# A change to a kernel

A Trainium2 kernel in Tile for eight cores. Each change is traced through the code before it is run; then its result is given, and at the end why.

## The inputs

From the reference program:

~~~python
kernel_name = 'mk_hybrid_d1_jaxref_r8_d49a73'
~~~

The reference program's inputs, by name, type and shape, before any split over the cores:

~~~text
L0_attn_a_x: bfloat16 [1, 1024, 256]
L0_attn_a_Wq: bfloat16 [256, 256]
L0_attn_a_bq: bfloat16 [256]
L0_attn_a_Bq: bfloat16 [16, 256]
L0_attn_a_Aq: bfloat16 [256, 16]
L0_attn_a_Wk: bfloat16 [256, 256]
L0_attn_a_bk: bfloat16 [256]
L0_attn_a_Bk: bfloat16 [16, 256]
L0_attn_a_Ak: bfloat16 [256, 16]
L0_attn_a_Wv: bfloat16 [256, 256]
L0_attn_a_bv: bfloat16 [256]
L0_attn_a_Bv: bfloat16 [16, 256]
L0_attn_a_Av: bfloat16 [256, 16]
L0_attn_a_Wo: bfloat16 [256, 256]
L0_attn_a_bo: bfloat16 [256]
L0_attn_a_Bo: bfloat16 [16, 256]
L0_attn_a_Ao: bfloat16 [256, 16]
L0_attn_b_Wqkv: bfloat16 [256, 16, 48]
L0_attn_b_bqkv: bfloat16 [16, 48]
L0_attn_b_Wout: bfloat16 [16, 16, 256]
L0_attn_b_bout: bfloat16 [256]
L0_ffn_w1: bfloat16 [1024, 256]
L0_ffn_b1: bfloat16 [1024]
L0_ffn_w2: bfloat16 [256, 1024]
L0_ffn_b2: bfloat16 [256]
~~~

## The kernel

This version passes the check below.

~~~python
from concourse import mybir
import concourse.bass as bass
from concourse.masks import make_identity
F32 = mybir.dt.float32
BF = mybir.dt.bfloat16
H16 = mybir.dt.float16
AF = mybir.ActivationFunctionType
ALU = mybir.AluOpType
AX = mybir.AxisListType
ET = mybir.EngineType
ALL = [list(range(8))]
C8 = ("core_a", "core_b", "hbm")
EXPSET = "natural_log_exp_and_others"
def input_shard_spec():
    spec = {f"L0_attn_a_W{n}": (C8, None) for n in "qkv"}
    spec |= {f"L0_attn_a_A{n}": (C8, None) for n in "qkv"}
    spec |= {f"L0_attn_a_b{n}": (C8,) for n in "qkv"}
    spec["L0_ffn_w1"] = (C8, None)
    spec["L0_ffn_w2"] = (None, C8)
    return spec
def kernel(tc, ins, outs):
    with tc.sbuf_pool(name="sb", bufs=1) as sb, tc.sbuf_pool(name="wk", bufs=2) as wk, tc.psum_pool(name="ps", bufs=1) as ps:
        body(tc, ins, outs, sb, wk, ps)
def body(tc, ins, outs, sb, wk, ps):
    nc = tc.nc
    out = outs[0]
    x = ins["L0_attn_a_x"][0]
    a = lambda k: ins["L0_attn_a_" + k]
    b = lambda k: ins["L0_attn_b_" + k]
    f = lambda k: ins["L0_ffn_" + k]
    S_ = lambda shape, dt=F32, nm="S": ps.tile(shape, dt, tag="S", bufs=2, name=nm)
    U_ = lambda shape, dt=F32, nm="U": ps.tile(shape, dt, tag="U", bufs=3, name=nm)
    V_ = lambda shape, dt=F32, nm="V": ps.tile(shape, dt, tag="V", bufs=1, name=nm)
    PE, ACT, DVE, POOL = nc.tensor, nc.scalar, nc.vector, nc.gpsimd
    xs = [sb.tile([128, k, 256], BF, name=f"x{c}") for c, k in enumerate((2, 2, 4))]
    xtile = lambda n: xs[min(n // 2, 2)][:, n % 2 if n < 4 else n - 4]
    astk = sb.tile([96, 48], BF, name="astk")
    wstk = sb.tile([96, 256], BF, name="wstk")
    bstk = sb.tile([48, 256], BF, name="bstk")
    bqk = sb.tile([128, 2], BF, name="bqk")
    bv1 = sb.tile([128, 32], BF, name="bv1")
    w1s = sb.tile([128, 256], BF, name="w1s")
    w2s = sb.tile([128, 2, 128], BF, name="w2s")
    wof = sb.tile([128, 2, 256], BF, name="wof")
    bof = sb.tile([128, 256], BF, name="bof")
    aos = sb.tile([128, 2, 16], BF, name="aos")
    b1r = sb.tile([128, 128], BF, name="b1r")
    br = sb.tile([128, 256], BF, name="br")
    bvr = sb.tile([128, 128], BF, name="bvr")
    wv = sb.tile([128, 2, 16, 16], BF, name="wv")
    wout = sb.tile([128, 2, 256], BF, name="wout")
    xo = sb.tile([128, 256], BF, name="xo")
    idb = sb.tile([128, 128], BF, name="idb")
    xv = x.rearrange("(p n) d -> p n d", n=8)
    sem = {k: tc.alloc_semaphore("ld_" + k) for k in ("w", "a", "b", "x0", "x1", "x2", "f", "o", "m")}
    sched = tc.manual_schedule(engines={ET.PE, ET.Activation, ET.DVE, ET.Pool})
    with sched:
        DVE.memset(astk[:], 0.0)
        warm = sb.tile([128, 512], H16, name="warm")
        DVE.memset(warm[:], 0.0)
        DVE.memset(b1r[:], 0.0)
        DVE.memset(br[:], 0.0)
        DVE.memset(bof[:], 0.0)
        DVE.memset(bvr[:], 0.0)
        DVE.memset(bqk[:], 0.0)
        for r in (32, 96):
            DVE.memset(bqk[r : r + 1, 1:2], 1.0)
        with tc.tile_critical(name="loads", done={
            (sem["w"], 96): [wstk, bstk], (sem["a"], 48): [astk], (sem["b"], 80): [bqk, bv1],
            (sem["x0"], 16): [xs[0]], (sem["x1"], 16): [xs[1]], (sem["x2"], 16): [xs[2]],
            (sem["f"], 32): [w1s, w2s], (sem["o"], 48): [wof, bof, aos],
            (sem["m"], 16 * 8): [b1r, br, bvr, wv, wout],
        }):
            sy = nc.sync
            def ldx(c):
                sy.dma_start(out=xs[c][:], in_=xv[:, 2 * c : 2 * c + (2, 2, 4)[c], :]).then_inc(sem[f"x{c}"], 16)
            for i, n in enumerate("qkv"):
                POOL.dma_start(out=astk[32 * i : 32 * i + 32, 16 * i : 16 * i + 16], in_=a("A" + n)[:, :]).then_inc(sem["a"], 16)
            for c in range(3):
                ldx(c)
            for i, n in enumerate("qkv"):
                sy.dma_start(out=wstk[32 * i : 32 * i + 32, :], in_=a("W" + n)[:, :]).then_inc(sem["w"], 16)
            for i, n in enumerate("qkv"):
                sy.dma_start(out=bstk[16 * i : 16 * i + 16, :], in_=a("B" + n)[:, :]).then_inc(sem["w"], 16)
            for i, v in enumerate((a("bq"), a("bk"))):
                for h in range(2):
                    sy.dma_start(out=bqk[64 * h : 64 * h + 16, i : i + 1], in_=v[16 * h : 16 * h + 16].unsqueeze(1)).then_inc(sem["b"], 16)
            sy.dma_start(out=bv1[:], in_=a("bv")[:].unsqueeze(0).broadcast_to([128, 32])).then_inc(sem["b"], 16)
            sy.dma_start(out=w1s[:], in_=f("w1")[:, :]).then_inc(sem["f"], 16)
            sy.dma_start(out=w2s[:], in_=f("w2").rearrange("(m p) f -> p m f", p=128)).then_inc(sem["f"], 16)
            sy.dma_start(out=wof[:], in_=a("Wo").rearrange("(m p) f -> p m f", p=128)).then_inc(sem["o"], 16)
            sy.dma_start(out=bof[0:16, :], in_=a("Bo")[:, :]).then_inc(sem["o"], 16)
            sy.dma_start(out=aos[:], in_=a("Ao").rearrange("(m p) f -> p m f", p=128)).then_inc(sem["o"], 16)
            for m in range(2):
                sy.dma_start(out=wv[:, m], in_=b("Wqkv")[128 * m : 128 * m + 128, :, 32:48]).then_inc(sem["m"], 16)
            sy.dma_start(out=wout[:], in_=b("Wout").rearrange("(m h) d o -> (h d) m o", m=2)).then_inc(sem["m"], 16)
            sy.dma_start(out=b1r[0:8, :], in_=f("b1")[:].rearrange("(r f) -> r f", r=8)).then_inc(sem["m"], 16)
            for i, v in enumerate((a("bo"), f("b2"), b("bout"))):
                sy.dma_start(out=br[i : i + 1, :], in_=v[:].unsqueeze(0)).then_inc(sem["m"], 16)
            sy.dma_start(out=bvr[0:16, 0:16], in_=b("bqkv")[:, 32:48]).then_inc(sem["m"], 16)
        make_identity(nc, idb[:])
        ACT.preload_act_table_set(EXPSET)
        wt = sb.tile([128, 2, 6, 64], H16, name="wt")
        DVE.memset(wt[:], 0.0)
        mxb = sb.tile([128, 9, 128], H16, name="mxb")
        DVE.memset(mxb[:], 0.0)
        va = sb.tile([128, 8, 34], H16, name="va")
        for col in (0, 33):
            DVE.memset(va[:, :, col : col + 1], 1.0)
        def busy(k, bank=U_, rows=128):
            dm = bank([128, 512], F32, "dm")
            for _ in range(k):
                PE.matmul(dm[:], warm[0:rows, 0:128], warm[0:rows, :], start=True, stop=True)
        busy(8)
        epsb = sb.tile([128, 1], F32, name="epsb")
        DVE.memset(epsb[:], 1e-5)
        neg1 = sb.tile([128, 2, 1], F32, name="neg1")
        DVE.memset(neg1[:], -1.0)
        mone = sb.tile([128, 1], H16, name="mone")
        DVE.memset(mone[:], -1.0)
        ones = sb.tile([128, 128], H16, name="ones")
        POOL.memset(ones[:], 1.0)
        cneg = sb.tile([128, 128], H16, name="cneg")
        POOL.memset(cneg[:], -1.0 / 256.0)
        onesf = sb.tile([128, 128], F32, name="onesf")
        POOL.memset(onesf[:], 1.0 / 262144.0)
        idh = sb.tile([128, 128], H16, name="idh")
        ACT.copy(idh[:], idb[:])
        idf = sb.tile([128, 128], F32, name="idf")
        ids = sb.tile([96, 96], BF, name="ids")
        ACT.copy(ids[:], idb[0:96, 0:96])
        ACT.mul(ids[0:32, :], idb[0:32, 0:96], 0.25)
        v0 = V_([128, 512], F32, "v0")
        at_ps, wt_ps, cm_ps = v0[0:48, 0:96], v0[:, 96:288].rearrange("p (m c) -> p m c", m=2), v0[:, 288:384]
        at = sb.tile([48, 96], H16, name="at")
        wtr = sb.tile([128, 2, 96], H16, name="wtr")
        def wt1():
            PE.matmul(at_ps, astk[:], ids[:], start=True, stop=True)
            ACT.mul(at[:], at_ps, 0.5)
        def wt2():
            for m in range(2):
                PE.matmul(wt_ps[:, m], wstk[:, 128 * m : 128 * m + 128], ids[:], start=True, stop=False)
                PE.matmul(wt_ps[:, m], bstk[:, 128 * m : 128 * m + 128], at[:], start=False, stop=True)
            ACT.copy(wtr[:], wt_ps)
        def wt3():
            for m in range(2):
                PE.matmul(cm_ps, cneg[:], wtr[:, m, :], start=(m == 0), stop=(m == 1))
            g6 = lambda ap: ap.rearrange("p m (g k) -> p m g k", k=16)
            DVE.tensor_tensor(wt[:, :, :, 0:16], g6(wtr[:]), g6(cm_ps.unsqueeze(1).broadcast_to([128, 2, 96])), ALU.add)
            POOL.tensor_scalar(bqf[:, 0:1], bqk[:, 0:1], 0.25, None, ALU.mult)
            POOL.tensor_copy(bqf[:, 1:2], bqk[:, 1:2])
        bqf = sb.tile([128, 2], F32, name="bqf")
        xT = sb.tile([128, 2, 8, 128], H16, name="xT")
        dg = sb.tile([128, 8, 128], H16, name="dg")
        QT = sb.tile([128, 8, 128], H16, name="QT")
        KT = sb.tile([128, 8, 128], H16, name="KT")
        QaT = sb.tile([128, 8, 128], H16, name="QaT")
        mv = sb.tile([128, 8, 2], F32, name="mv")
        rs = sb.tile([128, 8], F32, name="rs")
        lnv = sb.tile([128, 8], F32, name="lnv")
        def stats(c):
            sts = [wk.tile([128, 6], F32, name="st", tag="st", bufs=4) for _ in range(2)]
            for j in range(2):
                n = 2 * c + j
                DVE.bn_stats(sts[j][:], xtile(n))
            for j in range(2):
                DVE.bn_aggr(mv[:, 2 * c + j, :], sts[j][:])
        def rstd(h):
            sl = slice(4 * h, 4 * h + 4)
            ACT.activation(lnv[:, sl], mv[:, sl, 1], AF.Ln, bias=epsb[:])
            ACT.activation(rs[:, sl], lnv[:, sl], AF.Exp, scale=-0.5)
        def diag(n, act):
            if act:
                ACT.activation(dg[:, n, :], idh[:], AF.Copy, scale=rs[:, n : n + 1])
            else:
                DVE.tensor_scalar(dg[:, n, :], idh[:], rs[:, n : n + 1], None, ALU.mult)
        def xTp(c):
            xp = U_([128, 2, 2, 128], F32, "xp")
            for j in range(2):
                n = 2 * c + j
                for m in range(2):
                    PE.matmul(xp[:, m, j], xtile(n)[:, 128 * m : 128 * m + 128], dg[:, n, :], start=True, stop=True)
            return xp
        def xTe(c, xp):
            ACT.copy(xT[:, :, 2 * c : 2 * c + 2], xp[:])
        def proj(bank, i, lo, hi):
            pr = bank([128, hi - lo, 128], F32, "pr")
            for m in range(2):
                PE.matmul(pr[:], wt[:, m, 2 * i : 2 * i + 2], xT[:, m, lo:hi], start=(m == 0), stop=(m == 1))
            return pr
        def proje(pr, i, lo, hi, act):
            dst = (QT, KT)[i][:, lo:hi]
            if act:
                ACT.activation(dst, pr[:], AF.Identity, bias=bqf[:, i : i + 1])
            else:
                DVE.tensor_scalar(dst, pr[:], bqf[:, i : i + 1], None, ALU.add)
        def vproj():
            v_ps = V_([128, 8, 32], F32, "v_ps")
            for n in range(8):
                for m in range(2):
                    PE.matmul(v_ps[:, n], xT[:, m, n], wt[:, m, 4:6, 0:16], start=(m == 0), stop=(m == 1))
            yield
            vt = sb.tile([128, 8, 32], F32, name="vt")
            ACT.copy(vt[:], v_ps[:])
            POOL.tensor_add(va[:, :, 1:33], vt[:], bv1[:].unsqueeze(1).broadcast_to([128, 8, 32]))
            yield
        aoT = sb.tile([128, 256], BF, name="aoT")
        POOL.memset(aoT[:], 0.0)
        def w_wo1():
            ao_ps = V_([16, 2, 128], F32, "ao_ps")
            for m in range(2):
                PE.matmul(ao_ps[:, m], aos[:, m, :], idb[:], start=True, stop=True)
            return ao_ps
        def w_wo1e(ao_ps):
            DVE.tensor_scalar(aoT[0:16, :], ao_ps[:].rearrange("p a b -> p (a b)"), 0.5, None, ALU.mult)
        def w_wo2():
            wo_ps = S_([128, 2, 256], F32, "wo_ps")
            for i in range(2):
                PE.matmul(wo_ps[:, i, :], bof[:, 128 * i : 128 * i + 128], aoT[:], start=(i == 0), stop=False)
            for i in range(2):
                for m in range(2):
                    PE.matmul(wo_ps[:, i, 128 * m : 128 * m + 128], wof[:, m, 128 * i : 128 * i + 128], idb[:], start=False, stop=(i == 1 and m == 1))
            DVE.tensor_copy(wom[:], wo_ps[:])
        stats(0)
        stats(1)
        rstd(0)
        wt1()
        busy(1)
        diag(0, True)
        diag(1, True)
        wt2()
        busy(2)
        x0 = xTp(0)
        stats(2)
        stats(3)
        diag(2, False)
        diag(3, False)
        rstd(1)
        diag(4, False)
        diag(5, False)
        wt3()
        x1 = xTp(1)
        busy(2, V_)
        xTe(0, x0)
        xTe(1, x1)
        diag(6, False)
        diag(7, False)
        x2 = xTp(2)
        x3 = xTp(3)
        k0 = proj(S_, 1, 0, 4)
        proje(k0, 1, 0, 4, False)
        xTe(2, x2)
        k1 = proj(U_, 1, 4, 6)
        xTe(3, x3)
        q0 = proj(S_, 0, 0, 2)
        k2 = proj(U_, 1, 6, 8)
        ao_ps = w_wo1()
        proje(k1, 1, 4, 6, True)
        proje(q0, 0, 0, 2, False)
        w_wo1e(ao_ps)
        proje(k2, 1, 6, 8, True)
        pid = nc.scalar.partition_id()
        nc.scalar.dma_start(out=xo[:], in_=xv[:, bass.ds(pid, 1), :].rearrange("p o d -> p (o d)"))
        obuf = sb.tile([128, 8, 34], F32, name="obuf")
        on = sb.tile([128, 8, 2, 16], H16, name="on")
        pts = {}
        hd = lambda h: slice(64 * h, 64 * h + 64)
        def S(n, h):
            s = S_([128, 1024], F32, "s")
            for c in range(2):
                PE.matmul(s[:, 512 * c : 512 * c + 512], QT[hd(h), n, :], KT[hd(h), 4 * c : 4 * c + 4, :], start=True, stop=True)
                yield
            i = 8 + n if h and n == 0 else n
            DVE.tensor_reduce(mxb[:, i, 64 * h + 32 : 64 * h + 33], s[:], AX.X, ALU.max, negate=True)
            yield
        def tr(n, h=None, fill=0):
            qa = U_([128, 512], F32, "qa")
            for _ in range(fill):
                PE.matmul(qa[:], warm[:, 0:128], warm[:], start=True, stop=True)
            PE.matmul(qa[:, 0:128], idh[:], QT[:, n, :], start=True, stop=False)
            PE.matmul(qa[:, 0:128], mxb[:, 8 + n if h else n, :], idh[:], start=False, stop=True)
            rows = slice(0, 128) if h is None else hd(h)
            ACT.copy(QaT[rows, n, :], qa[rows, 0:128])
        def ST(n, u):
            h, c = UNITS[n][u]
            s2 = U_([128, 4, 128], F32, "s2")
            for k in range(4):
                PE.matmul(s2[:, k, :], KT[hd(h), 4 * c + k, :], QaT[hd(h), n, :], start=True, stop=True)
            pts[n, u] = s2
        H0, H1 = ((0, 0), (0, 1)), ((1, 0), (1, 1))
        UNITS = [H0 + H1] + [H1 + H0] * 7
        def both(*gens):
            for _ in zip(*gens):
                pass
        def EX(n, u):
            pt = wk.tile([128, 4, 128], H16, name="pt", tag="pt", bufs=14)
            ACT.activation(pt[:], pts[n, u][:], AF.Exp)
            pts[n, u] = pt
        last = {}
        def O_(n):
            return last[n] if n >= 6 else v1[:, n % 2, 0:34]
        def PV(n, us):
            for u in us:
                h, c = UNITS[n][u]
                for k in range(4):
                    PE.matmul(O_(n)[:, 17 * h : 17 * h + 17], pts[n, u][:, k, :], va[:, 4 * c + k, 17 * h : 17 * h + 17], start=(u == 0 and k == 0), stop=(u == 3 and k == 3))
        def fin(n):
            r = wk.tile([128, 2, 1], F32, name="r", tag="r")
            if n < 5:
                ACT.copy(obuf[:, n], O_(n))
                POOL.tensor_tensor(r[:], obuf[:, n, 0:34:33].unsqueeze(2), neg1[:], ALU.pow)
                POOL.tensor_mul(on[:, n], obuf[:, n, 1:33].rearrange("p (h d) -> p h d", h=2), r[:].broadcast_to([128, 2, 16]))
            else:
                DVE.reciprocal(r[:], O_(n)[:, 0:34:33].unsqueeze(2))
                DVE.tensor_mul(on[:, n], O_(n)[:, 1:33].rearrange("p (h d) -> p h d", h=2), r[:].broadcast_to([128, 2, 16]))
        ssum = sb.tile([128, 2], F32, name="ssum")
        ssall = sb.tile([128, 8, 2], F32, name="ssall")
        wom = sb.tile([128, 2, 256], H16, name="wom")
        tern = sb.tile([128, 2, 256], BF, name="tern")
        wmine = sb.tile([128, 2, 256], BF, name="wmine")
        wall = sb.tile([128, 8, 512], BF, name="wall")
        so = sb.tile([128, 256], H16, name="so")
        mB = sb.tile([128, 2, 256], H16, name="mB")
        bvT = sb.tile([16, 128], H16, name="bvT")
        wabs = sb.tile([128, 2, 256], BF, name="wabs")
        def w_abs():
            for i, w in ((0, w1s[:]), (1, w2s[:].rearrange("p a b -> p (a b)"))):
                POOL.tensor_scalar(wabs[:, i, :], w, 0.0, 2.0, ALU.max, ALU.mult)
        def w_sums():
            ss_ps = U_([128, 2], F32, "ss_ps")
            for i, w in ((0, w1s[:]), (1, w2s[:].rearrange("p a b -> p (a b)"))):
                for m in range(2):
                    sl = slice(128 * m, 128 * m + 128)
                    PE.matmul(ss_ps[:, i : i + 1], wabs[:, i, sl], ones[:, 0:1], start=(m == 0), stop=False)
                    PE.matmul(ss_ps[:, i : i + 1], w[:, sl], mone[:], start=False, stop=(m == 1))
            yield
            ACT.copy(ssum[:], ss_ps[:])
            with tc.collective(replica_groups=ALL, shared_outs=[ssall[:]], sems=1) as cc:
                (recv,) = cc.sems
                cc.remote_dma_broadcast_einops(ssall[:], ssum[:], remote_sem=recv, repeat="R p f -> S p R f")
                cc.wait_inc(recv, 16, acquire=[ssall[:]])
            yield
        def w_tern1():
            t_ps = U_([128, 16], F32, "t_ps")
            PE.matmul(t_ps[:], onesf[:], ssall[:].rearrange("p r t -> p (r t)"), start=True, stop=True)
            t8 = sb.tile([128, 8, 2], F32, name="t8")
            ACT.copy(t8[:].rearrange("p r t -> p (r t)"), t_ps[:])
            t4 = sb.tile([128, 4, 2], F32, name="t4")
            POOL.tensor_add(t4[:], t8[:, 0:4], t8[:, 4:8])
            t2 = sb.tile([128, 2, 2], F32, name="t2")
            POOL.tensor_add(t2[:], t4[:, 0:2], t4[:, 2:4])
            t1 = sb.tile([128, 2], F32, name="t1")
            POOL.tensor_add(t1[:], t2[:, 0], t2[:, 1])
            th = sb.tile([128, 2], F32, name="th")
            POOL.tensor_scalar(th[:], t1[:], 1e-8, 0.5, ALU.max, ALU.mult)
            nth = sb.tile([128, 2], F32, name="nth")
            POOL.tensor_scalar(nth[:], th[:], -1.0, None, ALU.mult)
            for i, w in ((0, w1s[:]), (1, w2s[:].rearrange("p a b -> p (a b)"))):
                g1 = wk.tile([128, 256], BF, name="g1", tag="g1")
                POOL.tensor_scalar(g1[:], w, th[:, i : i + 1], None, ALU.is_gt)
                g2 = wk.tile([128, 256], BF, name="g2", tag="g2")
                POOL.tensor_scalar(g2[:], w, nth[:, i : i + 1], None, ALU.is_lt)
                POOL.tensor_tensor(tern[:, i, :], g1[:], g2[:], ALU.subtract)
        def w_tern2():
            tp = S_([128, 2, 256], F32, "tp")
            for i in range(2):
                for m in range(2):
                    PE.matmul(tp[:, i, 128 * m : 128 * m + 128], tern[:, i, 128 * m : 128 * m + 128], idb[:], start=True, stop=True)
            DVE.tensor_copy(wmine[:], tp[:])
            with tc.collective(replica_groups=ALL, shared_outs=[wall[:]], sems=1) as cc:
                (recv,) = cc.sems
                cc.remote_dma_broadcast_einops(wall[:], wmine[:].rearrange("p a b -> p (a b)"), remote_sem=recv, repeat="R p f -> S p R f")
                cc.wait_inc(recv, 16, acquire=[wall[:]])
        sv = sb.tile([128, 2, 128], H16, name="sv")
        sel = sb.tile([128, 128], BF, name="sel")
        def w_sel():
            l4 = sb.tile([128, 4, 16], BF, name="l4")
            l2 = sb.tile([128, 2, 16], BF, name="l2")
            i8 = idb[:].rearrange("p (h d) -> p h d", d=16)
            POOL.tensor_add(l4[:], i8[:, 0:4], i8[:, 4:8])
            POOL.tensor_add(l2[:], l4[:, 0:2], l4[:, 2:4])
            POOL.memset(sel[:], 0.0)
            POOL.memset(sv[:], 0.0)
            POOL.tensor_add(sel[:, 0:16], l2[:, 0], l2[:, 1])
            POOL.tensor_copy(idf[:], idb[:])
        def w_b1():
            s8 = sb.tile([128, 2, 8, 16], F32, name="s8")
            s4 = sb.tile([128, 2, 4, 16], F32, name="s4")
            s2_ = sb.tile([128, 2, 2, 16], F32, name="s2_")
            POOL.tensor_add(s8[:], wv[:, :, 0:8], wv[:, :, 8:16])
            POOL.tensor_add(s4[:], s8[:, :, 0:4], s8[:, :, 4:8])
            POOL.tensor_add(s2_[:], s4[:, :, 0:2], s4[:, :, 2:4])
            POOL.tensor_add(sv[:, :, 0:16], s2_[:, :, 0], s2_[:, :, 1])
        svT = sb.tile([128, 384], H16, name="svT")
        def w_b2():
            so_ps = S_([128, 256], F32, "so_ps")
            for m in range(2):
                PE.matmul(so_ps[:], sel[:], wout[:, m, :], start=(m == 0), stop=(m == 1))
            DVE.tensor_copy(so[:], so_ps[:])
        def w_b3():
            bb = S_([128, 3, 128], F32, "bb")
            for m in range(2):
                PE.matmul(bb[:, m], sv[:, m], idh[:], start=True, stop=True)
            PE.matmul(bb[:, 2], bvr[:], ones[:], start=True, stop=True)
            DVE.tensor_copy(svT[:], bb[:].rearrange("p a b -> p (a b)"))
        def w_b4(m_ps):
            for m in range(2):
                PE.matmul(m_ps[:, m], svT[:, 128 * m : 128 * m + 128], so[:], start=True, stop=True)
            ACT.copy(mB[:], m_ps[:])
        def open_X(i):
            X = S_([128, 256], F32, "X")
            PE.matmul(X[:], idh[:, i : i + 1].broadcast_to([128, 128]), br[:], start=True, stop=False)
            return X
        def open_h():
            hp = [U_([128, 4, 128], F32, "hp") for _ in range(2)]
            for c in range(2):
                PE.matmul(hp[c][:], b1r[:], idh[:, 4 * c : 4 * c + 4].unsqueeze(2).broadcast_to([128, 4, 128]), start=True, stop=False)
            return hp
        w_sel()
        w_abs()
        both(S(0, 0), S(0, 1))
        q1 = proj(U_, 0, 2, 6)
        proje(q1, 0, 2, 6, True)
        q2 = proj(U_, 0, 6, 8)
        proje(q2, 0, 6, 8, True)
        ws = w_sums()
        next(ws)
        def unit(n, u):
            ST(n, u)
            EX(n, u)
        vp = vproj()
        next(vp)
        tr(0, 0)
        next(ws)
        next(vp)
        v1 = V_([128, 4, 128], F32, "v1")
        w_b1()
        both(S(1, 0))
        unit(0, 0)
        tr(0, 1, 1)
        s1 = S(1, 1)
        next(s1)
        unit(0, 1)
        next(s1), next(s1)
        unit(0, 2)
        s0 = S(2, 0)
        next(s0)
        ST(0, 3)
        next(s0), next(s0)
        EX(0, 3)
        w_tern1()
        tr(1, fill=1)
        both(S(2, 1))
        for n in range(1, 8):
            s0, s1 = (S(n + 2, 0), S(n + 2, 1)) if n < 6 else (iter(range(3)), iter(range(3)))
            unit(n, 0)
            next(s0)
            for _ in range(3 if n == 7 else 0):
                PE.matmul(v1[:, 2:4], warm[:, 0:128], warm[:, 0:256], start=True, stop=True)
            unit(n, 1)
            next(s0), next(s0)
            if n in (1, 2):
                tr(n + 1, fill=1)
            ST(n, 2)
            if n == 6:
                w_b2()
                tr(7)
                w_b3()
            EX(n, 2)
            if n == 7:
                PV(5, range(4))
                fin(5)
            next(s1)
            ST(n, 3)
            next(s1), next(s1)
            if 2 < n < 6:
                tr(n + 1)
            EX(n, 3)
            if n < 6:
                PV(n - 1, range(4))
                fin(n - 1)
            if n == 7:
                last[6] = S_([128, 34], F32, "o6")[:]
                PV(6, range(4))
                fin(6)
                last[7] = U_([128, 34], F32, "o7")[:]
            if n == 4:
                w_tern2()
        PV(7, range(4))
        fin(7)
        X = open_X(0)
        PE.matmul(X[:], idb[:], xo[:], start=False, stop=False)
        w_wo2()
        m_ps = U_([128, 2, 256], F32, "m_ps")
        w_b4(m_ps)
        OR = sb.tile([128, 8, 32], H16, name="OR")
        with tc.collective(replica_groups=ALL, shared_outs=[OR[:]], sems=1) as cc:
            (recv,) = cc.sems
            cc.remote_dma_broadcast_einops(OR[:], on[:].rearrange("p n h d -> p n (h d)"), remote_sem=recv, rearrange="R p S f -> S p R f")
            cc.wait_inc(recv, 16, acquire=[OR[:]])
        tpo = V_([128, 2, 128], H16, "tpo")
        ORf = OR[:].rearrange("p r c -> p (r c)")
        for m in range(2):
            PE.transpose(tpo[:, m], ORf[:, 128 * m : 128 * m + 128], idh[:])
        orT = sb.tile([128, 2, 128], H16, name="orT")
        DVE.tensor_copy(orT[:], tpo[:])
        for m in range(2):
            PE.matmul(X[:], orT[:, m], wom[:, m], start=False, stop=(m == 1))
        hp = open_h()
        def norm_T(X, i, opened=lambda Y: None, normed=lambda: None):
            Y = open_X(i)
            opened(Y)
            busy(2, V_)
            st = wk.tile([128, 6], F32, name="st2", tag="st2")
            DVE.bn_stats(st[:], X[:])
            m_ = wk.tile([128, 2], F32, name="mv2", tag="mv2")
            DVE.bn_aggr(m_[:], st[:])
            xf = wk.tile([128, 256], F32, name="xf", tag="xf")
            DVE.tensor_copy(xf[:], X[:])
            lv = wk.tile([128, 1], F32, name="lv", tag="lv")
            ACT.activation(lv[:], m_[:, 1:2], AF.Ln, bias=epsb[:])
            rr = wk.tile([128, 1], F32, name="rr", tag="rr")
            ACT.activation(rr[:], lv[:], AF.Exp, scale=-0.5)
            normed()
            PE.matmul(Y[:], idf[:], xf[:], start=False, stop=False)
            xn = wk.tile([128, 256], H16, name="xn", tag="xn")
            xt = wk.tile([128, 2, 128], H16, name="xt", tag="xt")
            tps = [V_([128, 128], H16, "tp0"), U_([128, 128], H16, "tp1")]
            for m in range(2):
                sl = slice(128 * m, 128 * m + 128)
                DVE.tensor_scalar(xn[:, sl], xf[:, sl], m_[:, 0:1], rr[:], ALU.subtract, ALU.mult)
                PE.transpose(tps[m][:], xn[:, sl], idh[:])
            for m in range(2):
                DVE.tensor_copy(xt[:, m], tps[m][:])
            return xt, Y
        def ffn(X, hp):
            xt, Y = norm_T(X, 1, normed=lambda: ACT.preload_act_table(AF.Gelu))
            g = wk.tile([128, 8, 128], H16, name="g", tag="g")
            for c in range(2):
                for m in range(2):
                    for k in range(4):
                        PE.matmul(hp[c][:, k, :], wall[:, 4 * c + k, 128 * m : 128 * m + 128], xt[:, m, :], start=False, stop=(m == 1 and k == 3))
            for c, p, q in ((0, 0, 2), (0, 2, 4), (1, 0, 2), (1, 2, 4)):
                ACT.activation(g[:, 4 * c + p : 4 * c + q, :], hp[c][:, p:q], AF.Gelu)
            for ft in range(8):
                PE.matmul(Y[:], g[:, ft, :], wall[:, ft, 256:512], start=False, stop=(ft == 7))
            return Y
        X = ffn(X, hp)
        ACT.preload_act_table_set(EXPSET)
        xt, Y = norm_T(X, 2, lambda Y: PE.matmul(Y[:], svT[:, 256:384], so[:], start=False, stop=False))
        for m in range(2):
            PE.matmul(Y[:], xt[:, m, :], mB[:, m, :], start=False, stop=(m == 1))
        hp = open_h()
        X = ffn(Y, hp)
        x4 = sb.tile([128, 256], BF, name="x4")
        DVE.tensor_copy(x4[:], X[:])
        every = sb.tile([128, 8, 256], BF, name="every")
        parts = [slice(32 * i, 32 * i + 32) for i in range(4)]
        with tc.collective(replica_groups=ALL, shared_outs=[every[p] for p in parts], sems=4) as cc:
            for p, recv in zip(parts, cc.sems):
                cc.remote_dma_broadcast_einops(every[p], x4[p, :], remote_sem=recv, repeat="R p f -> S p R f")
            for p, recv in zip(parts, cc.sems):
                cc.wait_inc(recv, 16, acquire=[every[p]])
        for i, p in enumerate(parts):
            (nc.sync, nc.scalar)[i % 2].dma_start(out=out[0].rearrange("(p n) d -> p n d", n=8)[p], in_=every[p])
~~~

## The check

Each version is built for the chip and then run in the instruction-level simulator with its race detector on. The run must end, and the outputs must be finite and agree with the reference within bounds. A version can fail by a data race, a semaphore race, a deadlock, NaN or inf, wrong values, a read of memory that it has not written, or a refusal by the build. The simulator fills memory that was never written with NaN and refuses most reads of bytes that still belong to an earlier tile. Tile gives a tile its slot at its first write; tiles of one tag take their slots in the order in which the code first writes them, while other ready work may be reordered; a deadlock over slots is found when the kernel is built.

## Change 1, to the kernel above

~~~diff
--- before.py
+++ after.py
@@ -235,16 +235,14 @@
         stats(3)
         diag(2, False)
         diag(3, False)
-        rstd(1)
-        diag(4, False)
-        diag(5, False)
-        wt3()
         x1 = xTp(1)
         busy(2, V_)
+        rstd(1)
+        for n in range(4, 8):
+            diag(n, False)
+        wt3()
         xTe(0, x0)
         xTe(1, x1)
-        diag(6, False)
-        diag(7, False)
         x2 = xTp(2)
         x3 = xTp(3)
         k0 = proj(S_, 1, 0, 4)
~~~

### Trace

1. Hunk, in order.
   - `rstd(1)`, `diag(4, False)`, `diag(5, False)` and `wt3()` leave their place before `x1 = xTp(1)`. They touch `lnv`, `rs`, `dg`, `cm_ps`, `wt`, `bqf`.
   - `x1 = xTp(1)` (tag U) and `busy(2, V_)` (tag V, one slot) now follow `diag(3, False)`.
   - `rstd(1)`, a loop of `diag(n, False)` for n = 4..7, and `wt3()` come after `busy(2, V_)`.
   - `diag(6, False)` and `diag(7, False)` move ahead of `xTe(0, x0)`.

2. Does `xTp(1)` still have its inputs? It reads `dg[:, 2]` and `dg[:, 3]`, written by `diag(2, False)` and `diag(3, False)`, which stay above it. Those read `rs[:, 2:4]`, written by `rstd(0)` over slice 0..3. The moved `rstd(1)` writes slice 4..7 only, so `xTp(1)` does not need it.

3. Do the later diagonals have their scales? `rstd(1)` reads `mv[:, 4:8, 1]`, written by `stats(2)` and `stats(3)`, both above. The loop reads `rs[:, 4]` to `rs[:, 7]` after `rstd(1)`. `xTp(2)` reads `dg` 4 and 5, and `xTp(3)` reads 6 and 7, all written by then. Each diagonal is still a VectorE `tensor_scalar` from SBUF `idh` to SBUF `dg`, with a [128, 1] F32 scalar; shapes and operands are unchanged.

4. Tag U, three slots. Early tiles in order: `dm` of `busy(8)`, `dm` of `busy(1)`, `dm` of `busy(2)`, `x0`, `x1`, then `x2`. The dummies have no reader and end with their matmuls. `x0` and `x1` are read by `xTe(0, x0)` and `xTe(1, x1)`, traced before `xTp(2)` and `xTp(3)`. `x2` takes the remaining slot and `x3` the one `x0` leaves. None of these evacuations depends on a later U tile, so tag U advances by itself.

5. Tag V, one slot. `V_` gives `bufs=1`. The first tile is `v0`, of 512 F32, one bank. Its views are `at_ps = v0[0:48, 0:96]`, `wt_ps` on columns 96:288 and `cm_ps` on 288:384. Accessors in traced order:
   - `wt1()`: the matmul to `at_ps`, then `ACT.mul(at[:], at_ps, 0.5)`.
   - `wt2()`: four matmuls to `wt_ps`, then `ACT.copy(wtr[:], wt_ps)`.
   - `wt3()`: `PE.matmul(cm_ps, cneg[:], wtr[:, m, :], ...)` twice, then the `DVE.tensor_tensor(wt[:, :, :, 0:16], ...)` that reads `cm_ps`.

6. Who is next on tag V? `busy(2, V_)` runs `dm = bank([128, 512], F32, "dm")`, a new V tile first written by `PE.matmul(dm[:], warm[0:rows, 0:128], warm[0:rows, :], ...)`. Before the change `wt3()` stood above it, so the dummy matmul waited for the VectorE read of `cm_ps`, whose inputs were all earlier. That wait could end.

7. Now `busy(2, V_)` precedes `wt3()`. Can the dummy take the slot after `wt2()`? A tile's release depends on all of its accessors, and `v0` still has the `cm_ps` matmuls and the VectorE read ahead. The first dummy matmul therefore waits for `wt3()`'s accesses to `v0`.

8. Can PE run `wt3()`'s matmuls first? `tc.manual_schedule(engines={ET.PE, ET.Activation, ET.DVE, ET.Pool})` fixes PE to code order, so the `cm_ps` matmuls stand behind the dummy matmul in one queue. The Trainium skill's PSUM page says MATMULs start and complete in program order; the TensorE reorder window only pulls weight loads ahead. The cycle is: dummy matmul waits for release of `v0`; release waits for the `tensor_tensor` reading `cm_ps`; that waits for the `cm_ps` matmuls; those wait behind the dummy matmul. Reordering other ready work does not help, since all links are in `v0` and the PE queue.

9. Could it show instead as an access to `v0` after another tile took its bank? That needs `v0` released before its last accessor, which the release rule excludes. The allocator holds the slot, and the scheduler finds no progress.

10. Remaining places. `wt3()` still precedes `proj(S_, 1, 0, 4)`, the first reader of `wt`, and the first `proje`, which reads `bqf`. Later V tiles (`ao_ps`, `v_ps`) come after all this and add nothing.

11. Weighing: data flow, tag U and operands hold. The one-slot tag V now needs a second tile on PE ahead of the first tile's remaining PE writes. This is certain on every schedule and should be found as a slot deadlock when the kernel is built, before any value is computed.

Verdict before the run: it deadlocks (chance of passing: 3 in 100).

### Result

The version deadlocked.

~~~text
concourse.bass_interp.DeadlockException: Deadlock detected!
Tile dm_281 (needed by I-282, InstMatmult from kernel.py::113) is waiting for a slot of tag 'V' of pool 'ps' (bufs=1); all of that tag's slots are held by v0_215.
If the tiles on a line above must be live at the same time, raise bufs= for their tag or give some of them another tag.
Core 0, ins I-283, InstMatmult from kernel.py::113 deadlocked waiting for instruction I-282, InstMatmult from kernel.py::113 to start in instruction I-283
Core 0, ins I-290, InstMatmult from kernel.py::147 deadlocked waiting for instruction I-283, InstMatmult from kernel.py::113 to start in instruction I-290
Core 0, ins I-291, InstMatmult from kernel.py::147 deadlocked waiting for instruction I-290, InstMatmult from kernel.py::147 to start in instruction I-291
Core 0, ins I-292, InstTensorTensor from kernel.py::149 deadlocked waiting for instruction I-291, InstMatmult from kernel.py::147 to complete in instruction I-292
Core 0, ins I-298, InstMatmult from kernel.py::182 deadlocked waiting for instruction I-291, InstMatmult from kernel.py::147 to start in instruction I-298
Core 0, ins I-299, InstMatmult from kernel.py::182 deadlocked waiting for instruction I-298, InstMatmult from kernel.py::182 to start in instruction I-299
Core 0, ins I-300, InstMatmult from kernel.py::182 deadlocked waiting for instruction I-299, InstMatmult from kernel.py::182 to start in instruction I-300
Core 0, ins I-301, InstMatmult from kernel.py::182 deadlocked waiting for instruction I-298, InstMatmult from kernels/ti
~~~

## Trying a fix

Steps 5 to 8 found this: `dm_281` is the dummy of `busy(2, V_)`, `v0_215` is `v0`, I-282 and I-283 are the dummy matmuls, I-290 and I-291 the `cm_ps` matmuls, I-292 their reader. The dummy needs a bank whose release does not wait for `wt3()`.

~~~diff
--- before.py
+++ after.py
@@ -237,5 +237,5 @@
         diag(3, False)
         x1 = xTp(1)
-        busy(2, V_)
+        busy(2)
         rstd(1)
         for n in range(4, 8):
~~~

`busy(2)` takes its `dm` from tag U, where `x0` and `x1` hold two of three slots and the earlier dummy has left the third. `x2` follows in that slot, `x3` after `xTe(0, x0)` and `k1` after `xTe(1, x1)`, all traced before their successors. `v0` keeps tag V until the `cm_ps` read, with `ao_ps` next. The bank total stays 8. The remaining risk is a fault that the build stop hid, and the trace shows none. Chance of passing: 95 in 100.

The patched version passed the check.

The run confirms that the build finds a slot for every tile and that the values hold in the simulator; the patched version was not run on a chip. The patch cures the fault: the dummy no longer needs the bank of `v0`, and the change's code order stays whole. It gives up the separate bank, since `x2` now follows the dummy on tag U. The other `busy(2, V_)`, in `norm_T`, needs no mending.

## Why change 1 failed

A tile is released only after all its accessors; that rule is Tile's. PE keeps code order under `manual_schedule`, which comes from the code. Before the change, `busy(2, V_)` stood after `wt3()`, so every access to `v0` preceded the dummy in code order.

On a chip. The build stops while the instructions are being ordered, so no program exists and nothing reaches a chip.

The trace in hindsight. The forecast was right. Steps 7 and 8 decided it, and they hold. The result bears out step 9: the build stopped on the slot, and no access to a bank already taken over was reported. The code order of PE in step 8, read from `manual_schedule`, is confirmed by the "to start" links. The patched version passed with the dummy still ahead of `wt3()`, so its place alone was no fault; the shared one-slot tag was needed too.

To carry over. When a write to a new tile of a one-slot tag is moved earlier on an engine kept in code order, check that no access to the tag's previous tile, late uses of its views included, has to wait for that write, whether by its place in an engine's queue, through an operand or otherwise. A later access on another engine that does not have to wait for that write in any way, its place in its own engine's queue included, does not close the cycle.
